# A change to a kernel

A Trainium2 kernel in raw Bass. Each change is traced through the code before it is run; then its result is given, and at the end why.

## The inputs

From the reference program:

~~~python
kernel_name = 'mk_xattn_ffn_d1_seqx_r4_87dd29'
~~~

The reference program's inputs, by name, type and shape:

~~~text
x: float32 [4, 512, 512]
ctx_1024: float32 [4, 512, 256]
L0_xattn_in_proj_w: float32 [512, 256]
L0_xattn_conv_w: float32 [512, 4]
L0_xattn_conv_b: float32 [512]
L0_xattn_x_proj_w: float32 [48, 512]
L0_xattn_dt_proj_w: float32 [512, 16]
L0_xattn_dt_proj_b: float32 [512]
L0_xattn_A_log: float32 [512, 16]
L0_xattn_D: float32 [512]
L0_ffn_w_gate: float32 [2048, 512]
L0_ffn_w_up: float32 [2048, 512]
L0_ffn_w_down: float32 [512, 2048]
L0_ffn_ln_weight: float32 [2048]
~~~

## The kernel

This version passes the check below. Parts that the changes do not touch are left out, as marked.

~~~python
from contextlib import ExitStack
import concourse.bass as bass
from concourse import mybir
F32 = mybir.dt.float32
BF16 = mybir.dt.bfloat16
ALU = mybir.AluOpType
ACT = mybir.ActivationFunctionType
AX = mybir.AxisListType
P = 128
NB, L, E = 4, 512, 512
DM, DS, DR, TAPS = 256, 16, 16, 4
KE = E // P
KL = L // P
KM = DM // P
INNER = 2048
KI = INNER // P
NJ = INNER // 512
TILES = NB * KL
# ... lines 19 to 24 stand in the diff
WELEMS = float(INNER * E)
class Steps:
    def __init__(self, eng, sem):
        self.eng, self.sem, self.n = eng, sem, 0
    def done(self, ins):
        ins.then_inc(self.sem, 1)
        self.n += 1
    def wait(self):
        self.eng.wait_ge(self.sem, self.n)
def tile(n):
    return 0 <= n < TILES
def mixer_ffn(nc, x, ctx_t, in_t, conv_w, conv_b, xp_t, dt_t, dt_b, a_log, d_skip, w_all, ln_w, out):
    es = ExitStack()
    with es:
        def sb(name, shape, dt=F32):
            return es.enter_context(nc.sbuf_tensor(name, shape, dt))
        def sem(name):
            return es.enter_context(nc.semaphore(name))
        arena = sb("arena", [P, 203 * 256])
        def part(at, kib):
            return arena[:, at * 256:(at + kib) * 256]
        delta_u = part(0, 64).rearrange("p (b w k l) -> p b w k l", b=NB, w=2, k=KE)
        turned = part(64, 32).rearrange("p (b k e) -> p b k e", b=NB, k=KL)
        x_all = part(164, 32).rearrange("p (t n) -> p t n", t=TILES)
        def gate_rows(b):
            return x_all[:, b * KL:(b + 1) * KL, :]
# ... lines 51 to 66 left out
        dB = part(112, 16).rearrange("p (s k e) -> p s k e", s=2, k=KL)
        dgB = part(198, 4).rearrange("p (s k e) -> p s k e", s=2, k=KL)
        hs = part(128, 32).rearrange("p (s k l) -> p s k l", s=RING, k=KE)
        c_bc = part(160, 4).rearrange("p (s l) -> p s l", s=2)
        skip = part(196, 2).rearrange("p (k e) -> p k e", k=KE)
        c_end = part(196, 2)
        xn_early = part(66, 6).rearrange("p (s n) -> p s n", s=EARLY)
        q1_early = part(74, 3).bitcast(BF16).rearrange("p (s n) -> p s n", s=EARLY)
# ... lines 75 to 81 left out
        q1_late = part(100, 3).bitcast(BF16).rearrange("p (s n) -> p s n", s=EARLY)
        q2 = part(88, 8).bitcast(BF16).rearrange("p (s n) -> p s n", s=2)
        q2T = part(104, 8).bitcast(BF16).rearrange("p (s k n) -> p s k n", s=2, k=KI)
        sg = part(112, 4).rearrange("p (s n) -> p s n", s=2)
        o_s = part(116, 4).rearrange("p (s n) -> p s n", s=2)
        sq_out = part(120, 4).bitcast(BF16)
        o_end = part(124, 2)
        h2 = part(128, 16).rearrange("p (s n) -> p s n", s=2)
        p2 = part(144, 16).rearrange("p (s n) -> p s n", s=2)
        ident = sb("ident", [P, P])
        identb = sb("identb", [P, P], BF16)
        ones = sb("ones", [P, P])
        bT = sb("bT", [P, NB, KL, DS])
        a_neg = sb("a_neg", [P, KE, DS])
# ... lines 96 to 102 stand in the diff
        wsum = sb("wsum", [P, 3])
        wmean = sb("wmean", [P, 3])
        winv = sb("winv", [P, 3])
        bst_x, mv_x = sb("bst_x", [P, KE, 6]), sb("mv_x", [P, NB, KE, 2])
        var_x, rstd_x = sb("var_x", [P, NB, KE]), sb("rstd_x", [P, NB, KE])
        bst, mv = sb("bst", [P, 6]), sb("mv", [P, 2])
        var2, rstd2 = sb("var2", [P, 2]), sb("rstd2", [P, 2])
        bia = sb("bia", [P, 1])
        am = sb("am", [P, 1])
        half_max = sb("half_max", [P, 3])
        ssq_end, var_end = sb("ssq_end", [P, 1]), sb("var_end", [P, 1])
        s1 = sb("s1", [P, 1])
        scales = sb("scales", [P, TILES, 2])
        ssq, amax, crm, mx, aq, dsc = [sb(n, [P, TILES]) for n in ("ssq", "amax", "crm", "mx", "aq", "dsc")]
        ps = es.enter_context(nc.psum_tensor("ps", [P, 8, 512], F32))
        G_BANK, U_BANK, DOWN_BANK = (4, 6, 0), (5, 7, 1), (2, 3)
        ps_q = ps[:, 6:8, :].rearrange("p a n -> p (a n)").bitcast(BF16).rearrange("p (k n) -> p k n", k=KI)
        def ps_end(half):
            return ps[:, half, :].bitcast(BF16).rearrange("p (k n) -> p k n", k=KI // 2)
        c_dram = nc.dram_tensor("c_rows", [NB, DS, L], F32).ap()
        wq_dram = nc.dram_tensor("w_ternary", [8, P, INNER], BF16).ap()
        names = """consts_loaded proj_loaded conv_loaded in_loaded started consts_set dve_consts
            in_proj_done tap0_done conv_steps u_ready xdbl_psum xdbl_ready
# ... lines 126 to 132 stand in the diff
        ctx_loaded = [sem(f"ctx_loaded{b}") for b in range(NB)]
        c_loaded = [sem("c_loaded0"), sem("c_loaded1")]
        x_loaded = [sem(f"x_loaded{b}") for b in range(NB)]
        x1_added = [sem(f"x1_added{b}") for b in range(NB)]
        q1T_done = [sem(f"q1T_done{t}") for t in range(TILES)]
        qT_done = [sem("qT_done0"), sem("qT_done1")]
        out_stored = [sem("out_stored0"), sem("out_stored1")]
        w_loaded = [[sem(f"w{w}_loaded{k}") for k in range(4)] for w in range(3)]
        wd_loaded = [sem(f"wd_loaded{k}") for k in range(4)]
        wq_stored = [[sem(f"w{w}_stored{k}") for k in range(4)] for w in range(2)]
        LAST = NB * DS - 1
        ACT_SUMMED, DVE_SUMMED = (5, 7, 7), (0, 1, 5)
        DVE_CUT, ACT_CUT = ((0, 0), (0, 3), (0, 1), (0, 2), (1, 1), (1, 0), (1, 2)), ((1, 3),)
# ... lines 146 to 165 left out
        def is_diag(k):
            return k % DS in DIAG
# ... lines 168 to 172 left out
        def xn(t):
            return xn_early[:, t, :] if t < EARLY else xn_late[:, t % 2, :]
        def q1(t):
            return (q1_early if t < EARLY else q1_late)[:, t % EARLY, :]
        def added(k, half):
            if k % DS == DS - 1 and half == 1:
                return "y_done", (k // DS + 1) * KL
            return "p_added", k * 2 + half + 1 - k // DS
# ... lines 181 to 184 left out
        def _(sp):
# ... lines 186 to 191 left out
            def load_ctx(b):
                sp.dma_start(ctx[:, :, b * L:b * L + L], ctx_v[:, :, b * L:b * L + L]).then_inc(ctx_loaded[b], 16)
# ... lines 194 to 226 left out
            sp.wait_ge(S["in_proj_done"], NB * 2)
# ... lines 228 to 243 left out
            sp.wait_ge(S["c_stored"], 16 * NB)
            def load_c(k):
                s, n = k % 2, k // 2
                hold(sp, "p_ready", k - 1)
                sp.dma_start(c_bc[:, s, :], c_dram[k // DS, k % DS, :].partition_broadcast(P)
                             ).then_inc(c_loaded[s], 16)
# ... lines 250 to 256 left out
            def turn_q1(t):
                sp.wait_ge(S["q1_ready"], t + 1)
                sp.dma_start(q1T[:, t, :, :], q1(t), transpose=True).then_inc(q1T_done[t], 16)
# ... lines 260 to 264 left out
            for b in range(NB):
                for n in range(DS):
                    if 1 < b * DS + n < LAST:
                        load_c(b * DS + n)
                    if n >= 4 and n % 2 == 0 and n < 12 and b > 0:
                        k = n // 2 - 2
                        sp.wait_ge(S["y_gated"], b * KL)
                        if b == 1:
                            load_ternary(wg, 0, k, "wg_loaded")
                        if b == 2:
                            load_ternary(wu, 1, k, "wu_loaded")
                        if b == 3 and k < 2:
                            load_down(k)
                        if b == 3 and k == 2:
                            load(lnw, ln_w.partition_broadcast(P), "lnw_loaded")
                    if b == 3 and n == 12:
# ... lines 281 to 288 stand in the diff
                if t == END:
                    sp.wait_ge(S["fin_end"], 1)
# ... lines 291 to 296 stand in the diff
                    store_out(t - 3)
                if tile(t - 1) and t - 1 < END - 1:
                    turn_q(t - 1)
                if tile(t + 2) and t + 2 >= EARLY:
                    turn_q1(t + 2)
            for s in range(2):
                sp.wait_ge(out_stored[s], 16 * (TILES // 2))
        @block.gpsimd
        def _(pool):
            own = Steps(pool, S["pool_steps"])
            own.done(nc.gpsimd.memset(ident[:], 0.0))
            own.wait()
# ... lines 309 to 323 left out
            load(xp_s[:, :, B_AT:XD], xp_v[:, :, DR:DR + 2 * DS], "proj_loaded")
# ... lines 325 to 336 left out
            def x_norm(b):
                for k in range(KE):
                    row = x_all[:, b * KE + k, :]
                    nc.gpsimd.tensor_scalar(row, row, mv_x[:, b, k, 0:1], rstd_x[:, b, k:k + 1], ALU.subtract,
                                            ALU.mult).then_inc(S["x_normed"], 1)
            def du(b):
# ... lines 343 to 348 left out
                nc.gpsimd.tensor_tensor(du_s[:, b % 2, :, :], delta_u[:, b, 0, :, :], delta_u[:, b, 1, :, :],
                                        ALU.mult).then_inc(S["du_ready"], 1)
# ... lines 351 to 358 left out
            pool.wait_ge(S["consts_loaded"], 16 * 2)
            for k in range(KE):
                nc.gpsimd.tensor_scalar(skip[:, k, :], ident[:], dsk[:, k:k + 1], None,
                                        ALU.mult).then_inc(S["skip_ready"], 1)
            du(0)
            du(1)
            du(2)
            du(3)
            def product(k):
                s = k % 2
                pool.wait_ge(c_loaded[s], (k // 2 + 1) * 16)
                pool.wait_ge(S["scan_done"], k * KE + KE)
# ... lines 371 to 380 stand in the diff
                nc.gpsimd.dma_start(gate_rows(b), x_v[:, b, :, :], accum_op=ALU.add).then_inc(x1_added[b], 16)
            def power(n, first, last):
                hold(pool, "var_ready", n)
                nc.gpsimd.tensor_tensor(rstd2[:, first:last], var2[:, first:last], mhalf[:, first:last],
                                        ALU.pow).then_inc(S["rstd_ready"], 1)
            def bias(t):
                pool.wait_ge(S["rstd_ready"], t + 1)
                hold(pool, "xn_ready", t)
                nc.gpsimd.tensor_scalar(bia[:], mv[:, 0:1], rstd2[:, 0:1], -1.0, ALU.mult,
# ... lines 390 to 412 stand in the diff
                w = slice(half * 1024, half * 1024 + 1024)
                nc.gpsimd.tensor_tensor(p2[:, s, w], h2[:, s, w], lnw[:, w], ALU.mult).then_inc(S["p2_ready"], 1)
            def weigh_end(j):
                hold(pool, "h_ready", END * 4 + j + 1, "q_ready", END - 1)
                w = slice(j * 512, j * 512 + 512)
                nc.gpsimd.tensor_tensor(p2[:, END % 2, w], h2[:, END % 2, w], lnw[:, w],
                                        ALU.mult).then_inc(S["p2_ready"], 1)
            def add_rows(t):
                pool.wait_ge(S["down_scaled"], t + 1)
                nc.gpsimd.tensor_tensor(o_s[:, t % 2, :], o_s[:, t % 2, :], x_all[:, t, :],
                                        ALU.add).then_inc(S["fin_done"], 1)
            pool.wait_ge(S["lnw_loaded"], 16)
# ... lines 425 to 430 stand in the diff
                    bias(t + 3)
                if tile(t - 3) and t < END:
                    add_rows(t - 3)
                if t < END:
                    weigh(t, t % 2, 0)
                    weigh(t, t % 2, 1)
            for j in range(1, NJ):
                weigh_end(j)
            power(EARLY + END + 2, 1, 2)
            add_rows(END - 3)
            add_rows(END - 2)
            add_rows(END - 1)
        @block.scalar
        def _(act):
            own = Steps(act, S["act_steps"])
            act.wait_ge(S["conv_loaded"], 16 * 2)
            def last_tap(b, h):
                act.wait_ge(S["in_proj_done"], b * 2 + h + 1)
                for j in range(2):
                    k = 2 * h + j
                    nc.scalar.activation(delta_u[:, b, 1, k, :], two("conv", b, h)[:, j, :], ACT.Identity,
                                         bias=cb[:, k:k + 1],
                                         scale=cw[:, k, TAPS - 1:TAPS]).then_inc(S["tap0_done"], 1)
# ... lines 454 to 467 left out
            def scale_weight(w, k):
                act.wait_ge(S["w_inv_ready"], w + 1)
                nc.scalar.activation(w_full(W_AT[w][k]), w_full(W_AT[w][k]), ACT.Identity, bias=magic[:],
                                     scale=winv[:, w:w + 1]).then_inc(S["w_scaled"], 1)
            def cut_weight(w, k):
                act.wait_ge(S["w_scaled"], w * 4 + k + 1)
                nc.scalar.activation(w_cut(W_AT[w][k]), halves(w_full(W_AT[w][k])), ACT.Sign,
                                     bias=minus_magic[:]).then_inc(S["w_staged_act"], 1)
            def keep_xdbl(g):
                act.wait_ge(S["xdbl_psum"], g + 1)
                nc.scalar.activation(xdbl[:, g, :], ps[:, 6, :], ACT.Identity,
                                     bias=row16[:]).then_inc(S["xdbl_ready"], 1)
            def keep_bT(g):
                act.wait_ge(S["bT_psum"], g + 1)
                nc.scalar.activation(bT[:, 2 * g:2 * g + 2, :, :], ps[:, 7, :].rearrange(
                    "p (k j n) -> p j k n", k=KL, j=2)[:, :, :, B_AT:C_AT], ACT.Copy).then_inc(S["bT_ready"], 1)
# ... lines 484 to 487 left out
            def decay():
# ... lines 489 to 491 left out
                own.done(nc.scalar.activation(a_neg[:], a_neg[:], ACT.Copy, scale=-1.0))
                own.wait()
            def inputs_of(k):
                b, n = k // DS, k % DS
# ... lines 496 to 498 left out
                for i in range(KL):
                    if is_diag(k):
                        nc.scalar.activation(dgB[:, slot(k), i, :], ident[:], ACT.Copy,
                                             scale=bT[:, b, i, n:n + 1]).then_inc(S["dB_ready"], 1)
                    else:
                        nc.scalar.activation(dB[:, slot(k), i, :], turned[:, b, i, :], ACT.Copy,
                                             scale=bT[:, b, i, n:n + 1]).then_inc(S["dB_ready"], 1)
# ... lines 506 to 556 left out
            act.wait_ge(S["c_stored"], 16 * NB)
# ... lines 558 to 561 left out
            decay()
            act.wait_ge(S["w_summed"], DVE_SUMMED[2])
            def norm(t):
                hold(act, "bias_ready", t + 1, "q1_ready", t - 1 if t > EARLY + 1 else 0)
                nc.scalar.activation(xn(t), x_all[:, t, :], ACT.Identity, bias=bia[:],
                                     scale=rstd2[:, 0:1]).then_inc(S["xn_ready"], 1)
            for b in range(NB):
                for n in range(DS):
                    k = b * DS + n
                    s = k % 2
                    if k > 0:
                        inputs_of(k)
                    for i in range(KE):
# ... lines 575 to 587 stand in the diff
            def scale_down(n):
                k = DOWN_ORDER[n]
                act.wait_ge(wd_loaded[k], 16)
                nc.scalar.activation(w_full(WD_AT[k]), w_full(WD_AT[k]), ACT.Identity, bias=magic[:],
                                     scale=winv[:, 2:3]).then_inc(S["wd_scaled"], 1)
            def cut_down(n):
                k = DOWN_ORDER[n]
                act.wait_ge(S["wd_scaled"], n + 1)
                nc.scalar.activation(w_cut(WD_AT[k]), halves(w_full(WD_AT[k])), ACT.Sign,
                                     bias=minus_magic[:]).then_inc(S["wd_cut"], 1)
            def round_x(t):
                act.wait_ge(S["s1_ready"], t + 1)
                nc.scalar.activation(xn(t), xn(t), ACT.Identity, bias=magic[:], scale=s1[:]).then_inc(S["x_rounded"], 1)
# ... lines 601 to 604 left out
            def scale_rows(t):
                hold(act, "down_psum", t + 1, out_stored[t % 2], t // 2 * 16)
                nc.scalar.activation(o_s[:, t % 2, :], ps[:, DOWN_BANK[t % 2], :], ACT.Copy,
                                     scale=dsc[:, t:t + 1]).then_inc(S["down_scaled"], 1)
            def silu(t, j):
                i = t * 4 + j
                hold(act, "g_psum", i + 1, "h_ready", i - 1)
                nc.scalar.activation(sg[:, j % 2, :], ps[:, G_BANK[i % 3], :], ACT.Silu,
                                     scale=scales[:, t, 0:1]).then_inc(S["sg_ready"], 1)
            for t in FFN_STEPS:
                s = t % 2
                silu(t, 0)
                if t == END:
# ... lines 618 to 623 stand in the diff
                                         accum_out=ssq[:, t - 1:t]).then_inc(S["ssq_ready"], 1)
                if tile(t - 3) and t < END:
                    scale_rows(t - 3)
                if t < END:
                    silu(t, 1)
                if t == 0:
                    scale_down(3)
                silu(t, 2)
                if t == 1:
                    cut_down(3)
                if t == END:
                    silu(t, 3)
                    hold(act, "h_ready", END * 4 + 2, "ssq_ready", END)
                    nc.scalar.activation(sq_out[:, 0:1024], h2[:, END % 2, 0:1024], ACT.Square,
                                         scale=scales[:, END, 1:2],
                                         accum_out=ssq[:, END:END + 1]).then_inc(S["ssq_ready"], 1)
                if tile(t - 1) and t < END:
# ... lines 641 to 647 stand in the diff
                if tile(t + 3):
                    norm(t + 3)
            def round_hidden(t):
                act.wait_ge(S["aq_ready"], t + 1)
                for half in range(2):
                    w = slice(half * 1024, half * 1024 + 1024)
                    nc.scalar.activation(p2[:, t % 2, w], p2[:, t % 2, w], ACT.Identity, bias=magic[:],
                                         scale=aq[:, t:t + 1]).then_inc(S["tq_ready"], 1)
            round_hidden(END - 1)
            hold(act, "h_ready", END * 4 + 4)
            nc.scalar.activation(sq_out[:, 1024:], h2[:, END % 2, 1024:], ACT.Square, scale=scales[:, END, 1:2],
                                 accum_out=ssq_end[:]).then_inc(S["ssq_end_ready"], 1)
            scale_rows(END - 3)
            scale_rows(END - 2)
            act.wait_ge(S["qT_psum"], 2)
            nc.scalar.activation(q2T[:, (END - 1) % 2, 8:16, :], ps_q[:, 8:16, :], ACT.Copy).then_inc(S["qT_copied"], 1)
            round_hidden(END)
            scale_rows(END - 1)
            act.wait_ge(S["qT_psum"], 4)
            nc.scalar.activation(q2T[:, END % 2, 8:16, :], ps_end(1), ACT.Copy).then_inc(S["qT_copied"], 1)
        @block.vector
        def _(dve):
            own = Steps(dve, S["dve_steps"])
            def step(ins):
                own.done(ins)
                own.wait()
# ... lines 674 to 679 stand in the diff
            nc.vector.tensor_copy(identb[:], ident[:]).then_inc(S["identb_ready"], 1)
            def conv(b, h):
                v = delta_u[:, b, 1, :, :]
                first = (b * 2 + h) * 6
                for i in range(1, TAPS):
                    for j in range(2):
                        k = 2 * h + j
                        if i == 1:
                            dve.wait_ge(S["tap0_done"], (b * 2 + h) * 2 + j + 1)
                        else:
                            dve.wait_ge(S["conv_steps"], first + (i - 2) * 2 + j + 1)
                        nc.vector.scalar_tensor_tensor(
                            out=v[:, k, i:], in0=two("conv", b, h)[:, j, 0:L - i],
                            scalar=cw[:, k, TAPS - 1 - i:TAPS - i], in1=v[:, k, i:], op0=ALU.mult,
                            op1=ALU.add).then_inc(S["conv_steps"], 1)
            def sum_weight(w, k):
                dve.wait_ge(w_loaded[w][k], 16)
                nc.vector.tensor_reduce(out=wstat[:, w * 4 + k:w * 4 + k + 1], in_=w_full(W_AT[w][k]), axis=AX.X,
                                        op=ALU.add, apply_absolute_value=True).then_inc(S["w_summed"], 1)
            def mean_weight(w):
                dve.wait_ge(S["w_total"], w + 1)
                m = wmean[:, w:w + 1]
                nc.vector.tensor_reduce(out=wsum[:, w:w + 1], in_=ps[:, 7, 0:4], axis=AX.X,
                                        op=ALU.add).then_inc(S["w_added"], 1)
                dve.wait_ge(S["w_added"], w + 1)
                nc.vector.tensor_scalar(m, wsum[:, w:w + 1], 1.0 / WELEMS, Q_EPS, ALU.mult,
# ... lines 706 to 708 left out
            def cut_weight(w, k):
                dve.wait_ge(S["w_scaled"], w * 4 + k + 1)
                out = w_cut(W_AT[w][k])
                nc.vector.tensor_scalar(out, halves(w_full(W_AT[w][k])), MAGIC, 1.0, ALU.subtract,
# ... lines 713 to 715 left out
            def x_stats(b):
# ... lines 717 to 723 left out
                nc.vector.tensor_scalar(var_x[:, b, :], mv_x[:, b, :, 1], LN_EPS, None,
                                        ALU.add).then_inc(S["x_var"], 1)
# ... lines 726 to 766 left out
            def scan(k):
                for i in range(KE):
                    if k >= RING:
                        hold(dve, *added(k - RING, i // 2))
                    dve.wait_ge(S["dA_ready"], k * KE + i + 1)
                    dve.wait_ge(S["dBu_ready"], k * KE + i + 1)
                    nc.vector.tensor_tensor_scan(out=hs[:, k % RING, i, :], data0=dA[:, k % 2, i, :],
                                                 data1=ps[:, 4 + i, :], initial=0.0, op0=ALU.mult,
                                                 op1=ALU.add).then_inc(S["scan_done"], 1)
                    if k >= DS and k % DS == 2 and i == 1:
                        gate_y(k // DS - 1)
            def gate_y(b):
                for c in range(KL):
                    row = x_all[:, b * KL + c, :]
                    dve.wait_ge(S["y_done"], b * KL + c + 1)
                    nc.vector.tensor_tensor(row, ps[:, c, :], row, ALU.mult).then_inc(S["y_gated"], 1)
            def variance(n, chain):
                if n is not None:
                    dve.wait_ge(x1_added[n // KL], 16)
                    step(nc.vector.bn_stats(bst[:], x_all[:, n, :]))
                    hold(dve, "bias_ready", n)
                    own.done(nc.vector.bn_aggr(mv[:], bst[:]))
                if chain is not None:
                    dve.wait_ge(S["ssq_ready"], chain + 1)
                    own.done(nc.vector.tensor_scalar(var2[:, 1:2], ssq[:, chain:chain + 1], 1.0 / INNER, RMS_EPS,
                                                     ALU.mult, ALU.add))
                own.wait()
                if n is not None:
                    step(nc.vector.tensor_scalar(var2[:, 0:1], mv[:, 1:2], LN_EPS, None, ALU.add))
                dve.sem_inc(S["var_ready"], 1)
            def scale_hidden(h):
                one = slice(h, h + 1)
                dve.wait_ge(S["rstd_ready"], EARLY + h + 2)
                own.wait()
                own.done(nc.vector.tensor_scalar(crm[:, one], rstd2[:, 1:2], scales[:, h, 1:2], None, ALU.mult))
# ... lines 802 to 807 left out
                step(nc.vector.tensor_scalar(mx[:, one], amax[:, one], crm[:, one], Q_EPS, ALU.mult, ALU.max))
                step(nc.vector.reciprocal(aq[:, one], mx[:, one]))
                nc.vector.tensor_scalar(aq[:, one], aq[:, one], crm[:, one], 127.0, ALU.mult,
                                        ALU.mult).then_inc(S["aq_ready"], 1)
                own.done(nc.vector.tensor_scalar(dsc[:, one], mx[:, one], 1.0 / 127.0, wmean[:, 2:3], ALU.mult,
                                                 ALU.mult))
            def scale_row(x):
                own.wait()
                dve.wait_ge(S["xn_ready"], x + 1)
                step(nc.vector.tensor_reduce(out=am[:], in_=xn(x), axis=AX.X, op=ALU.max, apply_absolute_value=True))
                step(nc.vector.tensor_scalar(am[:], am[:], Q_EPS, 1.0 / 127.0, ALU.max, ALU.mult))
                for w in range(2):
                    own.done(nc.vector.tensor_scalar(scales[:, x, w:w + 1], wmean[:, w:w + 1], am[:], None, ALU.mult))
                own.wait()
                nc.vector.reciprocal(s1[:], am[:]).then_inc(S["s1_ready"], 1)
            def cut_x(t):
                dve.wait_ge(S["x_rounded"], t + 1)
                if t >= 2 * EARLY:
                    dve.wait_ge(q1T_done[t - EARLY], 16)
                nc.vector.tensor_scalar(q1(t), xn(t), MAGIC, 127.0, ALU.subtract, ALU.min).then_inc(S["q1_ready"], 1)
            def biggest(t, half):
                dve.wait_ge(S["p2_ready"], t * 2 + half + 1)
                own.done(nc.vector.tensor_reduce(
                    out=half_max[:, half:half + 1], in_=p2[:, t % 2, half * 1024:half * 1024 + 1024], axis=AX.X,
                    op=ALU.max, apply_absolute_value=True))
            def biggest_end(part_of, first, last):
                dve.wait_ge(S["p2_ready"], END * 2 + last)
                own.done(nc.vector.tensor_reduce(
                    out=half_max[:, part_of:part_of + 1], in_=p2[:, END % 2, first * 512:last * 512], axis=AX.X,
                    op=ALU.max, apply_absolute_value=True))
            def gated_up(t, j):
                dve.wait_ge(S["sg_ready"], t * 4 + j + 1)
                dve.wait_ge(S["u_psum"], t * 4 + j + 1)
                nc.vector.tensor_tensor(h2[:, t % 2, j * 512:(j + 1) * 512], sg[:, j % 2, :], ps[:, U_BANK[(t * 4 + j) % 3], :],
                                        ALU.mult).then_inc(S["h_ready"], 1)
            for b in range(NB):
# ... lines 844 to 867 stand in the diff
                s = t % 2
                if t > 0:
                    gated_up(t, 0)
                if t == END:
                    gated_up(t, 1)
                if tile(t - 1) or tile(t + 3):
                    variance(t + 3 if tile(t + 3) else None, t - 1 if tile(t - 1) else None)
# ... lines 875 to 881 stand in the diff
                    scale_row(x_row)
                gated_up(t, 3 if t == END else 2)
                if tile(t - 1) and t < END:
                    dve.wait_ge(S["tq_ready"], t)
                    hold(dve, qT_done[1 - s], (t - 1) // 2 * 16)
                    nc.vector.tensor_scalar(q2[:, 1 - s, :], p2[:, 1 - s, :], MAGIC, 127.0, ALU.subtract,
                                            ALU.min).then_inc(S["q_ready"], 1)
                if x_row is not None:
                    cut_x(x_row)
                if t < END:
                    gated_up(t, 3)
                    biggest(t, 0)
            def cut_half(t, half):
                w = slice(half * 1024, half * 1024 + 1024)
                dve.wait_ge(qT_done[t % 2], t // 2 * 16)
                dve.wait_ge(S["tq_ready"], END - 1 + 2 * (t - END + 1) + half + 1)
                nc.vector.tensor_scalar(q2[:, t % 2, w], p2[:, t % 2, w], MAGIC, 127.0, ALU.subtract,
                                        ALU.min).then_inc(S["q_ready"], 1)
            dve.wait_ge(S["ssq_ready"], END + 1)
            own.done(nc.vector.tensor_scalar(var_end[:], ssq[:, END:END + 1], 1.0 / INNER, RMS_EPS, ALU.mult, ALU.add))
# ... lines 902 to 907 left out
            step(nc.vector.tensor_scalar(var2[:, 1:2], ssq_end[:], 1.0 / INNER, var_end[:], ALU.mult, ALU.add))
            dve.sem_inc(S["var_ready"], 1)
# ... lines 910 to 918 left out
            nc.vector.scalar_tensor_tensor(out=o_end, in0=ps[:, DOWN_BANK[END % 2], :],
                                           scalar=dsc[:, END:END + 1], in1=x_all[:, END, :], op0=ALU.mult,
                                           op1=ALU.add).then_inc(S["fin_end"], 1)
        @block.tensor
        def _(pe):
# ... lines 924 to 929 left out
            def conv(b, h):
                pe.wait_ge(ctx_loaded[b], 16)
                to = take("conv", b, h)
                for j in range(2):
                    k = 2 * h + j
                    for c in range(KM):
                        last = mm(to[:, j, :], in_s[:, c, k * P:(k + 1) * P], ctx[:, c, b * L:(b + 1) * L],
# ... lines 937 to 946 left out
            def turn_xdbl(g):
                pe.wait_ge(S["xdbl_ready"], g + 1)
                for c in range(KL):
# ... lines 950 to 1036 left out
            pe.wait_ge(S["w_mean_done"], 3)
            pe.wait_ge(S["szT_ready"], NB * 2)
            pe.wait_ge(S["duT_ready"], 6)
            def turn(k, i):
                pe.wait_ge(S["dB_ready"], k * KL + KL)
                hold(pe, "scan_done", (k - 1) * KE + i + 1)
                for c in range(KL):
                    to = ps[:, 4 + i, c * P:(c + 1) * P]
                    if is_diag(k):
                        last = mm(to, turned[:, k // DS, c, i * P:(i + 1) * P], dgB[:, slot(k), c, :], start=True,
                                  stop=True)
                    else:
                        last = nc.tensor.transpose(to, dB[:, slot(k), c, i * P:(i + 1) * P], ident[:])
# ... lines 1050 to 1057 stand in the diff
                    if n == 0 and i == 0:
                        hold(pe, "y_gated", (b - 1) * KL + c + 1)
                    last = mm(ps[:, c, i * P:(i + 1) * P], hs[:, k % RING, i, c * P:(c + 1) * P], ident[:],
                              start=(n == 0 and i == 0), stop=(n == DS - 1), is_transpose=True,
                              skip_group_check=True)
                    if n == DS - 1 and i == KE - 1:
                        last.then_inc(S["y_done"], 1)
                    elif c == KL - 1 and i % 2 == 1:
                        last.then_inc(S["p_added"], 1)
            def add_skip(b, i, c):
                if b == 0 and c == 0:
                    pe.wait_ge(S["skip_ready"], i + 1)
                mm(ps[:, c, i * P:(i + 1) * P], delta_u[:, b, 1, i, c * P:(c + 1) * P], skip[:, i, :], start=False,
# ... lines 1071 to 1074 left out
            pe.wait_ge(S["duT_ready"], NB * 2)
            for k in range(LAST):
                for i in range(KE):
                    if k + 2 <= LAST:
                        turn(k + 2, i)
                    if k > 0:
                        add(k - 1, i)
                        if 4 <= (k - 1) % DS < 4 + KL:
                            add_skip((k - 1) // DS, i, (k - 1) % DS - 4)
# ... lines 1084 to 1087 left out
                hold(pe, "h_ready", i - 2)
                for bank, w, done in ((G_BANK[i % 3], wg, "g_psum"), (U_BANK[i % 3], wu, "u_psum")):
                    for c in range(KE):
                        last = mm(ps[:, bank, :], q1T[:, t, c, :], w[:, c, j * 512:(j + 1) * 512],
                                  start=(c == 0), stop=(c == KE - 1))
                    last.then_inc(S[done], 1)
            def turned_by_dma(t):
                pe.wait_ge(qT_done[t % 2], (t // 2 + 1) * 16)
            def down(t, first, end):
                hold(pe, "down_scaled", t - 1)
                for c in range(first, end):
                    last = mm(ps[:, DOWN_BANK[t % 2], :], q2T[:, t % 2, c, :], wd(c), start=(c == 0), stop=(c == KI - 1))
                if end == KI:
# ... lines 1101 to 1116 stand in the diff
                        gate_and_up(t, j)
# ... lines 1118 to 1123 stand in the diff
                        down(END - 3, 0, 8)
            down(END - 3, 8, KI)
            def turn_end(t, to, first):
                for c in range(to.shape[1]):
                    last = nc.tensor.transpose(to[:, c, :], q2[:, t % 2, (first + c) * P:(first + c + 1) * P], identb[:])
                last.then_inc(S["qT_psum"], 1)
            pe.wait_ge(S["identb_ready"], 1)
            turned_by_dma(END - 2)
            down(END - 2, 0, KI)
            pe.wait_ge(S["h_ready"], END * 4 + 2)
            for half in range(2):
                pe.wait_ge(S["q_ready"], END + half)
                turn_end(END - 1, ps_q[:, half * 8:half * 8 + 8, :], half * 8)
# ... lines 1137 to 1141 left out
            for half in range(2):
                pe.wait_ge(S["q_ready"], END + half + 2)
                turn_end(END, ps_end(half), half * 8)
# ... lines 1145 to 1148 left out
def kernel(**inputs):
# ... lines 1150 to 1154 left out
    arrays = {
        "x": g["x"],
        "ctx_t": g["ctx_1024"].reshape(NB * L, DM).T,
# ... lines 1158 to 1172 left out
    out = nc.dram_tensor("out", (NB, L, E), F32, kind="ExternalOutput").ap()
    mixer_ffn(nc, *args, out)
    return run_bass_kernel_spmd(nc, [arrays], core_ids=[0]).results[0]["out"]
~~~

## The check

Each version is built for the chip and then run in the instruction-level simulator with its race detector on. The run must end, and the outputs must be finite and agree with the reference within bounds. A version can fail by a data race, a semaphore race, a deadlock, NaN or inf, wrong values, a read of memory that it has not written, or a refusal by the build. The simulator fills memory that was never written with NaN and refuses most reads of bytes that still belong to an earlier tile.

## Change 1, to the kernel above

~~~diff
--- before.py
+++ after.py
@@ -19,6 +19,7 @@
 B_AT, C_AT, XD = 32, 48, 64
 LN_EPS, Q_EPS, RMS_EPS = 1e-5, 1e-5, 1e-6
 EARLY = 3
+SCALED = 2
 RING = 4
 DIAG = (1, 4, 6, 11, 13, 15)
 MAGIC = 1.5 * 2.0 ** 23
@@ -96,7 +97,7 @@
         cw = sb("cw", [P, KE, TAPS])
         cb = sb("cb", [P, KE])
         dsk = sb("dsk", [P, KE])
-        magic, minus_magic = sb("magic", [P, 1]), sb("minus_magic", [P, 1])
+        magic, minus_magic, top, magic_top = [sb(n, [P, 1]) for n in ("magic", "minus_magic", "top", "magic_top")]
         mhalf = sb("mhalf", [P, 8])
         row16 = sb("row16", [P, 1])
         wstat = sb("wstat", [P, 3 * 4])
@@ -126,7 +127,7 @@
             x_var x_rstd x_normed xT_psum szT_psum szT_ready skip_ready bT_psum bT_ready v_psum delta_ready du_ready
             duT_psum duT_ready c_stored w_summed w_summed_act w_total w_mean_done w_inv_ready w_scaled w_cut w_staged_act w_added
             w_staged wd_scaled wd_cut dA_ready dB_ready dBu_ready scan_done p_ready p_added y_done y_gated
-            lnw_loaded wg_loaded wu_loaded var_ready rstd_ready bias_ready xn_ready s1_ready x_rounded q1_ready p_last c_end_loaded
+            lnw_loaded wg_loaded wu_loaded var_ready rstd_ready bias_ready xn_ready s1_ready x_rounded x_clipped q1_ready p_last c_end_loaded
             g_psum u_psum sg_ready h_ready ssq_ready p2_ready aq_ready tq_ready q_ready
             identb_ready qT_psum qT_copied qT_end ssq_end_ready fin_end down_psum down_scaled fin_done dve_steps act_steps pool_steps""".split()
         S = {n: sem(n) for n in names}
@@ -281,8 +282,8 @@
                         hold(sp, *added(b * DS + 8, 0))
                         load(c_end, c_dram[NB - 1, DS - 1, :].partition_broadcast(P), "c_end_loaded")
                         load_down(3)
-                    if b == 3 and n in (9, 13):
-                        turn_q1(n // 4 - 2)
+                    if b == 3 and n == 9:
+                        turn_q1(0)
             sp.wait_ge(S["dA_ready"], NB * DS * KE)
             load_down(2)
             def store_out(t):
@@ -291,6 +292,7 @@
                 else:
                     sp.wait_ge(S["fin_done"], t + 1)
                 sp.dma_start(out_v[:, t, :], o_end if t == END else o_s[:, t % 2, :]).then_inc(out_stored[t % 2], 16)
+            turn_q1(1)
             turn_q1(2)
             for t in range(TILES + 3):
                 if tile(t - 3):
@@ -371,10 +373,6 @@
                 nc.gpsimd.tensor_tensor(hs[:, k % RING, :, :], hs[:, k % RING, :, :],
                                         c_bc[:, s:s + 1, :].to_broadcast([P, KE, L]),
                                         ALU.mult).then_inc(S["p_ready"], 1)
-            def first_half(k, c):
-                nc.gpsimd.tensor_tensor(hs[:, k % RING, 0:2, :], hs[:, k % RING, 0:2, :],
-                                        c.rearrange("p (a l) -> p a l", a=1).to_broadcast([P, 2, L]),
-                                        ALU.mult).then_inc(S["p_ready"], 1)
             x_v = x.rearrange("b (k p) n -> p b k n", p=P)
             def add_x(b):
                 pool.wait_ge(S["y_gated"], (b + 1) * KL)
@@ -390,23 +388,14 @@
                                         ALU.mult).then_inc(S["bias_ready"], 1)
             for b in range(NB):
                 for n in range(DS):
-                    if b * DS + n < LAST - 1:
+                    if b * DS + n < LAST:
                         product(b * DS + n)
                     if n == 3 and b > 0:
                         add_x(b - 1)
-                    if b == NB - 1 and n % 4 == 0 and n // 4 < EARLY:
+                    if b == NB - 1 and n % 4 == 0 and n // 4 < SCALED:
                         power(n // 4 + 1, 0, 1)
-                    if b == NB - 1 and n in (6, 10):
-                        t = n // 4 - 1
-                        pool.wait_ge(S["x_rounded"], t + 1)
-                        nc.gpsimd.tensor_scalar(q1(t), xn(t), MAGIC, 127.0, ALU.subtract,
-                                                ALU.min).then_inc(S["q1_ready"], 1)
-            pool.wait_ge(c_loaded[(LAST - 1) % 2], ((LAST - 1) // 2 + 1) * 16)
-            pool.wait_ge(S["scan_done"], (LAST - 1) * KE + 2)
-            first_half(LAST - 1, c_bc[:, (LAST - 1) % 2, :])
-            pool.wait_ge(S["c_end_loaded"], 16)
-            pool.wait_ge(S["scan_done"], LAST * KE + 2)
-            first_half(LAST, c_end)
+            power(EARLY, 0, 1)
+            bias(EARLY - 1)
             add_x(NB - 1)
             def weigh(t, s, half):
                 hold(pool, "h_ready", t * 4 + 2 * half + 2, "q_ready", t - 1)
@@ -425,6 +414,8 @@
             for t in FFN_STEPS:
                 if t == END:
                     weigh_end(0)
+                if t == 0:
+                    pool.wait_ge(S["xn_ready"], EARLY)
                 if tile(t - 1) or tile(t + 3):
                     power(EARLY + t + 1, 0 if tile(t + 3) else 1, 2 if tile(t - 1) else 1)
                 if tile(t + 3):
@@ -575,13 +566,20 @@
                         hold(act, "scan_done", (k - 2) * KE + i + 1)
                         nc.scalar.activation(dA[:, s, i, :], delta_u[:, b, 0, i, :], ACT.Exp,
                                              scale=a_neg[:, i, n:n + 1]).then_inc(S["dA_ready"], 1)
-                    if b == NB - 1 and n >= 4 and n % 4 == 0:
+                    if b == NB - 1 and n in (4, 8):
                         norm(n // 4 - 1)
-                    if b == NB - 1 and n >= 6 and n % 4 == 2:
+                    if b == NB - 1 and n in (6, 10):
                         t = n // 4 - 1
                         act.wait_ge(S["s1_ready"], t + 1)
                         nc.scalar.activation(xn(t), xn(t), ACT.Identity, bias=magic[:],
                                              scale=s1[:]).then_inc(S["x_rounded"], 1)
+                    if b == NB - 1 and n == 7:
+                        act.wait_ge(S["x_rounded"], 1)
+                        nc.scalar.activation(xn(0), xn(0), ACT.Relu, bias=magic_top[:],
+                                             scale=-1.0).then_inc(S["x_clipped"], 1)
+                        act.wait_ge(S["x_clipped"], 1)
+                        nc.scalar.activation(q1(0), xn(0), ACT.Identity, bias=top[:],
+                                             scale=-1.0).then_inc(S["q1_ready"], 1)
             act.preload_act_table_set("silu_and_others")
             act.wait_ge(S["w_inv_ready"], 3)
             DOWN_ORDER = (0, 1, 3, 2)
@@ -618,6 +616,7 @@
                     silu(t, 1)
                 if t == 0:
                     cut_down(2)
+                    norm(EARLY - 1)
                 if tile(t - 1):
                     hold(act, "h_ready", t * 4, "ssq_ready", t - 1)
                     nc.scalar.activation(sq_out, h2[:, 1 - s, :], ACT.Square, scale=scales[:, t - 1, 1:2],
@@ -641,7 +640,7 @@
                     hold(act, "aq_ready", t)
                     nc.scalar.activation(p2[:, 1 - s, :], p2[:, 1 - s, :], ACT.Identity, bias=magic[:],
                                          scale=aq[:, t - 1:t]).then_inc(S["tq_ready"], 1)
-                if tile(t + 2) and t + 2 >= EARLY:
+                if tile(t + 2) and t + 2 >= SCALED:
                     round_x(t + 2)
                 if tile(t) and t < END:
                     silu(t, 3)
@@ -674,6 +673,8 @@
             nc.vector.memset(xp_s, 0.0).then_inc(S["started"], 1)
             nc.vector.memset(dt_s, 0.0).then_inc(S["started"], 1)
             step(nc.vector.memset(ones[:], 1.0))
+            step(nc.vector.memset(top[:], 127.0))
+            step(nc.vector.memset(magic_top[:], MAGIC + 127.0))
             nc.vector.memset(magic[:], MAGIC).then_inc(S["dve_consts"], 1)
             nc.vector.memset(minus_magic[:], -MAGIC).then_inc(S["dve_consts"], 1)
             dve.wait_ge(S["consts_set"], 1)
@@ -844,24 +845,23 @@
                 for n in range(DS):
                     scan(b * DS + n)
                     t = n // 4
-                    if b == NB - 1 and n % 4 == 0 and t > 0:
+                    if b == NB - 1 and n % 4 == 0 and 0 < t <= SCALED:
                         scale_row(t - 1)
-                    if b == NB - 1 and n % 4 == 0 and t < EARLY:
+                    if b == NB - 1 and n % 4 == 0 and t < SCALED:
                         variance(t, None)
-                    if b == NB - 1 and n % 4 == 2 and t < EARLY:
+                    if b == NB - 1 and n % 4 == 2 and t < SCALED:
                         dve.wait_ge(S["rstd_ready"], t + 1)
                         nc.vector.tensor_scalar(bia[:], mv[:, 0:1], rstd2[:, 0:1], -1.0, ALU.mult,
                                                 ALU.mult).then_inc(S["bias_ready"], 1)
-            def second_half(k, c):
-                nc.vector.tensor_tensor(hs[:, k % RING, 2:4, :], hs[:, k % RING, 2:4, :],
-                                        c.rearrange("p (a l) -> p a l", a=1).to_broadcast([P, 2, L]),
+            dve.wait_ge(S["scan_done"], LAST * KE + KE)
+            dve.wait_ge(S["c_end_loaded"], 16)
+            for half in range(2):
+                rows = slice(half * 2, half * 2 + 2)
+                nc.vector.tensor_tensor(hs[:, LAST % RING, rows, :], hs[:, LAST % RING, rows, :],
+                                        c_end.rearrange("p (a l) -> p a l", a=1).to_broadcast([P, 2, L]),
                                         ALU.mult).then_inc(S["p_last"], 1)
-            dve.wait_ge(S["scan_done"], LAST * KE + KE)
-            dve.wait_ge(c_loaded[(LAST - 1) % 2], ((LAST - 1) // 2 + 1) * 16)
-            second_half(LAST - 1, c_bc[:, (LAST - 1) % 2, :])
-            dve.wait_ge(S["c_end_loaded"], 16)
-            second_half(LAST, c_end)
-            cut_x(2)
+            variance(EARLY - 1, None)
+            cut_x(1)
             gated_up(0, 0)
             gate_y(NB - 1)
             for t in FFN_STEPS:
@@ -875,7 +875,7 @@
                 if tile(t - 1):
                     biggest(t - 1, 1)
                 gated_up(t, 2 if t == END else 1)
-                x_row = t + 2 if tile(t + 2) and t + 2 >= EARLY else None
+                x_row = t + 2 if tile(t + 2) and t + 2 >= SCALED else None
                 if tile(t - 1):
                     scale_hidden(t - 1)
                 if x_row is not None:
@@ -1050,8 +1050,8 @@
                 last.then_inc(S["dBu_ready"], 1)
             def add(k, i):
                 b, n = k // DS, k % DS
-                if k >= LAST - 1 and i >= 2:
-                    pe.wait_ge(S["p_last"], k - LAST + 2)
+                if k == LAST:
+                    pe.wait_ge(S["p_last"], i // 2 + 1)
                 else:
                     pe.wait_ge(S["p_ready"], k + 1)
                 for c in range(KL):
@@ -1101,16 +1101,14 @@
                     last.then_inc(S["down_psum"], 1)
             for loaded in ("wg_loaded", "wu_loaded"):
                 pe.wait_ge(S[loaded], 16 * 4)
-            for i in range(2):
-                add(LAST - 1, i)
             pe.wait_ge(S["scan_done"], NB * DS * KE)
             gate_and_up(0, 0)
-            for i in range(2, KE):
+            for i in range(KE):
                 add(LAST - 1, i)
             for i in range(KE):
                 add(LAST, i)
             gate_and_up(0, 1)
-            pe.wait_ge(S["y_gated"], NB * KL)
+            pe.wait_ge(S["y_gated"], NB * KL - 2)
             for t in FFN_STEPS:
                 for j in range(NJ):
                     if tile(t) and t * 4 + j > 1:
@@ -1118,6 +1116,7 @@
                     if j == 3 and tile(t - 2) and t < END - 1:
                         turned_by_dma(t - 2)
                         pe.wait_ge(S["wd_cut"], 4)
+                        pe.wait_ge(S["y_gated"], NB * KL)
                         down(t - 2, 0, KI)
                     if t == END and j == 1:
                         turned_by_dma(END - 3)
~~~

### Trace

1. Inventory, in diff order.
   - `SCALED = 2`; two new [P,1] fp32 tensors `top`, `magic_top`; one new semaphore `x_clipped`.
   - SP: `turn_q1(0)` stays at n==9; `turn_q1(1)` moves after `load_down(2)`, before `turn_q1(2)`.
   - Pool: `first_half` is gone; `product` runs for k 0..62; `power(1)`, `power(2)` run in the loop, then `power(3)`, `bias(2)`; both q1 writes are removed; a wait `xn_ready >= 3` is added at t=0.
   - ACT: norms 0 and 1 and roundings 0 and 1 stay in the loop; at n==7 a Relu and an Identity make q1(0); `norm(2)` and `round_x(2)` move to t=0.
   - DVE: two memsets; scale rows 0 and 1 and variances 0 and 1 stay in the loop; `p_last` now covers both halves of k=63; `variance(2)`, `cut_x(1)` follow; x_row is 2 at t=0.
   - PE: `add` waits change, `add(62)` moves after `gate_and_up(0, 0)`, `y_gated` drops to 14 with a second wait of 16 before `down`.

2. Space and semaphores. The arena takes 203*1024 = 207872 bytes. The small tensors sum as follows: ident, identb, ones 1280; bT 1024; a_neg 256; cw, cb, dsk 96; magic pair 8; mhalf, row16 36; wstat 48; wsum/wmean/winv 36; x statistics 352; bst, mv, var2, rstd2 48; bia, am, half_max, ends, s1 32; scales 128; six rows 384. That is 3728, now 3736, for 211608 against about 212,800. Rounding each to 32 bytes adds well under 1 KiB. The printed semaphores number about 140, under the 256 on the core, of which some are reserved. Both fit.

3. Arithmetic of q1(0). After rounding, xn holds MAGIC + r. The Relu computes max(0, -(MAGIC+r) + MAGIC+127) = max(0, 127-r). MAGIC+127 = 12583039 is below 2^24, so it is exact. Identity with scale -1 and bias 127 gives min(r, 127), equal to the old Pool formula; integers to 127 are exact in bf16. The Trainium skill gives the affine as one fused multiply-add with a single rounding, and lists relu in every table set. Values hold.

4. Are the ACT in-place steps ordered? Relu waits `x_rounded` 1 and Identity waits `x_clipped` 1. DVE's read of xn(0) in `scale_row(0)` precedes `s1_ready` 1. `top` and `magic_top` are written under `step`, hence complete before DVE reaches `s1_ready`, which ACT has waited on. Nothing is open here.

5. `q1_ready` now has ACT as incrementer 1 and DVE for 2 and up. Can DVE's increment meet SP's wait for 1? `cut_x(1)` waits `x_rounded` 2, incremented at n=10 on ACT behind the n=7 Identity. The skill calls the ACT queue strict FIFO. `turn_q1(1)` and `turn_q1(2)` then meet only DVE's second and third. Ordered.

6. SP at n==9 blocks until ACT passes k=55. That needs `s1_ready` 1 from DVE at n=4, and C rows through 57 are already issued. No cycle.

7. Row 2's statistics. `variance(2)` waits x1_added[0] and `bias_ready` 2, then gives `var_ready` 3. Could `power(3)` overwrite rstd2[:,0:1] while `norm(1)` reads it? DVE ran `scale_row(1)` at n=8, which waits `xn_ready` 2, before `variance(2)`. `bias(2)` waits `rstd_ready` 3 and `xn_ready` 2, so bia is free. `bias_ready` 3 is Pool's, after DVE's two.

8. At t=0 DVE's `variance(3)` waits `bias_ready` 3 before overwriting mv, and var2 was read by `power(3)` before that increment. `var_ready` 4 may now come before `norm(2)` finishes reading rstd2. Does `power(4)` race? The added Pool wait `xn_ready >= 3` stands before it and closes this; it also precedes `bias(3)`.

9. Deadlock search around t=0. ACT goes silu(0,0), cut_down(2), norm(2), silu(0,1), silu(0,2), round_x(2), silu(0,3), norm(3). norm(2) needs `bias_ready` 3, issued by Pool before `add_x(3)`. DVE goes gated_up(0,0), gate_y(3), variance(3), gated_up(0,1), scale_row(2), gated_up(0,2), cut_x(2). scale_row(2) has `xn_ready` 3 by then, and gives `s1_ready` 3 for round_x(2), which gives `x_rounded` 3. norm(3) needs `bias_ready` 4, from Pool after `xn_ready` 3 and `var_ready` 4. s1 is overwritten only after DVE has waited `x_rounded` 2 in cut_x(1). It ends.

10. Last products. Products 0..62 give `p_ready` 63; `add(62)` waits 63. `add(63, i)` waits `p_last` 1 for i 0,1 and 2 for i 2,3, matching DVE rows 0:2 then 2:4. DVE waits `scan_done` 256 and `c_end_loaded` 16 first. SP's last C load, k=62, waits `p_ready` 61. No remaining wait asks for 64.

11. Moved reads of hs. h2 slot 0 is at 128-136 KiB, hs slot 0 (k=60), whose add precedes gate_and_up(0,0), and gated_up waits `u_psum`. p2 slot 0 is at 144-152, hs slot 2 (k=62), now read later by PE. Pool's weigh(0) comes after add_x(3), which waits `y_gated` 16 and so all `y_done`. Safe.

12. PSUM. gate_and_up(0,0) uses banks 4 and 5 after `scan_done` 256; (0,1) uses 6 and 7. (0,2) uses banks 0 and 1: does `y_gated` 14 cover them? gate_y(3) reads bank c in order and raises 13, 14, 15, 16, so 14 means banks 0 and 1 are read. Banks 2 and 3 are written first by `down(0)` at t=2, j=3, behind the added wait of 16. (0,3) returns to 4 and 5 with `h_ready` 1.

13. xn(2) and q1(1) live later than before. Could `load_down(2)`, whose address is not printed, hit them? The earlier code also left xn(2) and q1(2) in use beside that load and did not wait for transpose 1 before it, so an overlap would already have been a race. q1(1) keeps slot 1 of `q1_early`, at 75 KiB; late tiles use other slots. The q1T address lines are left out. All transposes stay on SP, one stream.

14. Forecast: no fault is found. The riskiest new access is Pool's write of rstd2 by `power(4)` against norm(2), closed by `pool.wait_ge(S["xn_ready"], EARLY)`; next is PE's early write to banks 0 and 1, closed by `y_gated` 14. The version should pass, with residual doubt in the left-out overlays.

Verdict before the run: it passes the check (chance of passing: 88 in 100).

### Result

The version passed the check. It also gave the right result on a Trainium2 chip.

## Why change 1 passed

A near version failed with a data race:

~~~text
RaceCondition: Single-core race (core 0)
WRITE(rstd2) without proper synchronization with prior op READ(rstd2) which is Activation instruction #584, but this WRITE is only synchronized with Activation instructions through #582.
Prior Instruction I-1835 : ACT Activation wait:S[bias_ready]>=3 out=[dt.float32@arena_set+17920:[[51968, 128], [1, 512]]] in=[dt.float32@arena_set+43008:[[51968, 128], [1, 512]], dt.float32@bia_set:[[1, 128], [1, 1]], dt.float32@rstd2_set:[[2, 128], [1, 1]], 0] func=ActivationFunctionType.Identity  update:S[xn_ready]++1
[cut]
~~~

From that version to this one:

~~~diff
--- before.py
+++ after.py
@@ -415,4 +415,6 @@
                 if t == END:
                     weigh_end(0)
+                if t == 0:
+                    pool.wait_ge(S["xn_ready"], EARLY)
                 if tile(t - 1) or tile(t + 3):
                     power(EARLY + t + 1, 0 if tile(t + 3) else 1, 2 if tile(t - 1) else 1)
~~~

The easiest place to break is `rstd2[:, 0:1]`. `norm(EARLY - 1)` on ACT reads it as its scale, and it now runs at t=0. On Pool, `power(4)` writes the same column at t=0.

In the earlier kernel `norm(2)` ran in the scan loop, and DVE's `scale_row(2)` waited `xn_ready` 3 before `variance(3)` could raise `var_ready` to 4, so `power(4)` was ordered behind the read. Now `variance(3)` comes before `scale_row(2)`. It waits only for `x1_added` and `bias_ready` 3, the same count that releases `norm(2)`, so `var_ready` 4 says nothing about that read. The `xn_ready` wait in `bias(3)` stands after `power(4)`, too late.

The line that closes this is `pool.wait_ge(S["xn_ready"], EARLY)`. The near version lacks only these two lines. Its message names a WRITE(rstd2) against an Activation that waits `bias_ready>=3` and raises `xn_ready`. That Activation's output offset 17920 = 70·256 is `xn(2)`, and its input 43008 is row 2 of `x_all`, so it is `norm(2)`. The message does not print the writer; it is likely `power(4)`.

The deciding rule comes from the code and the message: an overwrite by another engine needs a wait that covers the earlier read.

The trace in hindsight. The forecast was right. Step 8 decided it: it asked whether `power(4)` races with `norm(2)` and named the added wait. The near run confirms the hazard.

Step 12 has one false detail: "Banks 2 and 3 are written first by `down(0)`". `DOWN_BANK[0]` is 2, so `down(0)` writes bank 2 alone; bank 3 follows with `down(1)`. The wait for 16 covers both.

Step 9's ACT list omits `scale_down(3)`, and step 13 omits that `xn(1)` also lives longer, until `cut_x(1)`. Step 13 rested on left-out addresses and on the earlier kernel. The result settles its doubt about `load_down(2)` for the checker, and the chip run gave right values.

To carry over. When a read is moved later on one engine, find which wait ordered the next overwrite behind it, and check that this wait still comes before the overwrite, not merely somewhere after it on the writer's queue.
